# A change to a kernel

A Trainium2 kernel in Tile. Each change is traced through the code before it is run; then its result is given, and at the end why.

## The kernel

This version passes the check below. Parts that the changes do not touch are left out, as marked.

~~~python
import math
from contextlib import ExitStack, nullcontext
import concourse.bass as bass
import concourse.tile as tile
from concourse import mybir
from concourse.bass import ds
from concourse.masks import make_identity
from concourse._compat import with_exitstack
F32 = mybir.dt.float32
I32 = mybir.dt.int32
AF = mybir.ActivationFunctionType
ALU = mybir.AluOpType
AX = mybir.AxisListType
DVE = mybir.EngineType.DVE
SP = mybir.EngineType.SP
PSUM = bass.MemoryType.PSUM
DRAM = bass.MemoryType.DRAM
P = 128
F = 32
T = 5
G = 25
W = 64
U = 5
V = 16
EPS_LN = 1e-5
COMBOS = [(0, 0, 0), (0, 1, 1), (1, 0, 1), (1, 1, 0), (1, 1, 1), (2, 1, 1)]
def split(n):
    p = max(d for d in range(1, P + 1) if n % d == 0)
    return p, n // p
@with_exitstack
def kernel_body(
    ctx: ExitStack,
    tc: tile.TileContext,
    x_in: bass.AP,
# ... lines 35 to 41 left out
    w0: bass.AP,
    w1: bass.AP,
    l2_g: bass.AP,
    l2_mu: bass.AP,
    l2_sigma: bass.AP,
    l2_root: bass.AP,
    l2_bias: bass.AP,
    l3_w1: bass.AP,
# ... lines 50 to 55 left out
):
    nc = tc.nc
    N = x_in.shape[0]
    NG = src_t.shape[0]
    GT = G * T
    NS = NG * G
    SE = T * P
    PB, NB = split(N)
    PQ, RQ = split(NS)
    const = ctx.enter_context(tc.tile_pool(name="const", bufs=1))
    dram = ctx.enter_context(tc.tile_pool(name="dram", bufs=1, space=DRAM))
    ident = const.tile([P, P], F32, name="ident")
    make_identity(nc, ident)
    iota_s = const.tile([P, W], F32, name="iota_s")
# ... lines 70 to 72 left out
    psc = ctx.enter_context(tc.tile_pool(name="psc", bufs=1, space=PSUM))
    consts = psc.tile([P, W + P], F32, name="consts")
    iota_w, before_p = consts[:, 0:W], consts[:, W : W + P]
    nc.vector.tensor_copy(iota_w, iota_s)
    past = const.tile([P, 1], F32, name="past")
# ... lines 78 to 80 left out
    before = const.tile([P, P], F32, name="before")
# ... lines 82 to 92 left out
    eps_ln = const.tile([P, 1], F32, name="eps_ln")
    nc.vector.memset(eps_ln, EPS_LN)
    base_i = const.tile([1, NS], I32, name="base_i")
    src_all = const.tile([P, NG, GT], I32, name="src_all")
    rel_all = const.tile([P, NG, GT], F32, name="rel_all")
    wins_i = const.tile([1, NG], I32, name="wins_i")
    wide_i = const.tile([1, 1], I32, name="wide_i")
    nc.sync.dma_start(src_all, src_t.rearrange("n p g -> p n g"))
    with tc.tile_pool(name="pre", bufs=1) as pre:
        low_d = dram.tile([NS], F32, name="low_d")
        win_d = dram.tile([NS], I32, name="win_d")
        low = pre.tile([PQ, RQ], F32, name="low")
        low_i = pre.tile([PQ, RQ], I32, name="low_i")
        high_i = pre.tile([PQ, RQ], I32, name="high_i")
        dst_v = dst_n.rearrange("(q r e) -> q r e", r=RQ, e=SE)
        d_i = pre.tile([PQ, RQ, SE], I32, name="d_i")
# ... lines 109 to 112 left out
        span = pre.tile([PQ, RQ], I32, name="span")
        nc.vector.tensor_tensor(span, high_i, low_i, ALU.subtract)
        win = pre.tile([PQ, RQ], I32, name="win")
# ... lines 116 to 121 left out
        base_bc = pre.tile([P, NS], F32, name="base_bc")
        nc.sync.dma_start(base_bc, low_row.to_broadcast([P, NS]))
        nc.vector.tensor_copy(base_i, base_bc[0:1, :])
        dst_all = pre.tile([P, NG, GT], I32, name="dst_all")
# ... lines 126 to 132 left out
        win_row = pre.tile([1, NG, G], I32, name="win_row")
        nc.sync.dma_start(win_row, win_d.rearrange("(a n g) -> a n g", a=1, g=G))
        win_f = pre.tile([1, NG], F32, name="win_f")
        nc.vector.tensor_reduce(win_f, win_row, AX.X, ALU.max)
        nc.vector.tensor_scalar(wins_i, win_f, 1.0, None, op0=ALU.max)
        wide = pre.tile([1, 1], F32, name="wide")
        nc.vector.tensor_reduce(wide, win_f, AX.X, ALU.max)
        nc.vector.tensor_scalar(wide_i, wide, 1.0, None, op0=ALU.min)
    NT = NG * GT
    NM = N // 2
    PT, RT = split(NT)
    rel_d = dram.tile([NT * P], F32, name="rel_d")
    pair_d = dram.tile([NT], I32, name="pair_d")
    over_i = const.tile([1, 1], I32, name="over_i")
    more_i = const.tile([1, NG], I32, name="more_i")
    nid = const.tile([P, 2], F32, name="nid")
    with tc.tile_pool(name="pre1", bufs=1) as pre:
        mw_d = dram.tile([NT], F32, name="mw_d")
        t_i = pre.tile([PT, RT, P], I32, name="t_i")
        nc.sync.dma_start(t_i, dst_n.rearrange("(q r e) -> q r e", r=RT, e=P))
        pair = pre.tile([PT, RT], I32, name="pair")
        even = pre.tile([PT, RT], I32, name="even")
        top = pre.tile([PT, RT], I32, name="top")
        nc.vector.tensor_reduce(even, t_i, AX.X, ALU.min)
        nc.vector.tensor_reduce(top, t_i, AX.X, ALU.max)
        nc.vector.tensor_scalar(pair, even, 1, None, op0=ALU.logical_shift_right)
        nc.vector.tensor_scalar(even, pair, 1, None, op0=ALU.logical_shift_left)
        nc.sync.dma_start(pair_d.rearrange("(q r) -> q r", r=RT), pair)
        rel_p = pre.tile([PT, RT, P], F32, name="rel_p")
        nc.vector.tensor_tensor(
            rel_p, t_i, even[:, :, None].to_broadcast([PT, RT, P]), ALU.subtract
        )
        nc.sync.dma_start(rel_d.rearrange("(q r e) -> q r e", r=RT, e=P), rel_p)
        nc.vector.tensor_tensor(top, top, even, ALU.subtract)
        nc.vector.tensor_scalar(top, top, int(math.log2(V)), None, op0=ALU.logical_shift_right)
        mw = pre.tile([PT, RT], F32, name="mw")
        nc.vector.tensor_copy(mw, top)
        nc.sync.dma_start(mw_d.rearrange("(q r) -> q r", r=RT), mw)
        mw_row = pre.tile([1, NG, GT], F32, name="mw_row")
        nc.sync.dma_start(mw_row, mw_d.rearrange("(a n g) -> a n g", a=1, g=GT))
        more = pre.tile([1, NG], F32, name="more")
        nc.vector.tensor_reduce(more, mw_row, AX.X, ALU.max)
        over = pre.tile([1, 1], F32, name="over")
        nc.vector.tensor_reduce(over, more, AX.X, ALU.max)
        nc.vector.tensor_scalar(over_i, over, 1.0, None, op0=ALU.min)
        nc.vector.tensor_scalar(more_i, more, 1.0, None, op0=ALU.max)
        pid = pre.tile([P, 1], I32, name="pid")
        nc.gpsimd.iota(pid, pattern=[[0, 1]], base=0, channel_multiplier=1)
        nc.vector.tensor_scalar(pid, pid, 4, None, op0=ALU.logical_shift_right)
        for h in range(2):
            nc.vector.tensor_scalar(
                nid[:, h : h + 1], pid, 2.0, float(h), op0=ALU.mult, op1=ALU.add
            )
    wc0 = const.tile([P, 2, F], F32, name="wc0")
    wc1 = const.tile([F, 16, F], F32, name="wc1")
    nc.sync.dma_start(wc1, w1.rearrange("a b i o -> i (a b) o"))
    wc2 = const.tile([97, F + 1], F32, name="wc2")
    nc.vector.memset(wc2, 0.0)
    for k in range(3):
        nc.sync.dma_start(wc2[k * F : (k + 1) * F, 0:F], l2_g[:, k * F : (k + 1) * F])
    nc.vector.memset(wc2[96:97, F : F + 1], 1.0)
    root = const.tile([F, F], F32, name="root")
    nc.sync.dma_start(root, l2_root)
    bias_bc = const.tile([P, F], F32, name="bias_bc")
    nc.sync.dma_start(bias_bc, l2_bias.rearrange("(a o) -> a o", a=1).to_broadcast([P, F]))
    mu_bc = const.tile([P, 6], F32, name="mu_bc")
    nc.sync.dma_start(
        mu_bc, l2_mu.rearrange("k d -> (k d)").rearrange("(a o) -> a o", a=1).to_broadcast([P, 6])
    )
    isg_bc = const.tile([P, 6], F32, name="isg_bc")
# ... lines 203 to 206 left out
    nc.vector.tensor_tensor(isg_bc, isg_bc, isg_bc, ALU.mult)
    nc.vector.tensor_scalar(isg_bc, isg_bc, 1e-15, None, op0=ALU.add)
    nc.vector.reciprocal(isg_bc, isg_bc)
    hw = const.tile([P, 1], F32, name="hw")
    hb = const.tile([P, 1], F32, name="hb")
# ... lines 212 to 214 left out
    wr = const.tile([P, 4, 8, 16], F32, name="wr")
    b2r = const.tile([P, 4, 8, 16], F32, name="b2r")
    dists = [const.tile([P, 3, P], F32, name=f"dist{i}") for i in range(2)]
    for d in dists:
        nc.vector.memset(d, 0.0)
    wc3 = const.tile([80, F], F32, name="wc3")
    nc.vector.memset(wc3, 0.0)
    nc.sync.dma_start(wc3[0:8, 0:8], ident[0:8, 0:8])
    for f in range(3):
        nc.sync.dma_start(wc3[8 + 24 * f : 32 + 24 * f, 8:F], ident[0:24, 0:24])
    cent = const.tile([P, 4], F32, name="cent")
    for k in range(4):
        nc.vector.memset(cent[:, k : k + 1], -1.0 + 2.0 * k / 3.0)
    with (
        tc.tile_pool(name="wpre", bufs=1) as wpre,
        tc.tile_pool(name="wps", bufs=2, space=PSUM) as wps,
    ):
        rows = wpre.tile([8, 248], F32, name="rows")
        nc.sync.dma_start(rows, cg_rows)
        coef = wpre.tile([P, 2, 6, 3], F32, name="coef")
        nc.sync.dma_start(coef, cg_coef.rearrange("c p i k -> p c i k"))
        wm = wpre.tile([8, 6, 8], F32, name="wm")
        nc.sync.dma_start(wm, w0.rearrange("i m o -> m i o"))
        nc.vector.memset(wc0, 0.0)
        for c, n in ((0, 124), (1, 124)):
            pw = wps.tile([P, 6, 8], F32, name="pw")
# ... lines 241 to 247 left out
            we = wpre.tile([P, 6, 8], F32, name="we")
# ... lines 249 to 255 left out
        w2s = wpre.tile([P, 384], F32, name="w2s")
        b2s = wpre.tile([P, 384], F32, name="b2s")
# ... lines 258 to 262 left out
        ca = 0.5 / math.sqrt(math.pi)
        c0 = ca / math.sqrt(3.0)
        c1 = 1.0 / math.sqrt(8.0 * math.pi)
        c2 = 1.0 / math.sqrt(24.0 * math.pi)
        tmp = wpre.tile([P, 8, 8], F32, name="tmp")
        for w, r in ((w2s, wr), (b2s, b2r)):
# ... lines 269 to 274 left out
            nc.vector.scalar_tensor_tensor(
                r[:, 0, :, 8:16], r11[:, 0], n1 * c0, tmp, op0=ALU.mult, op1=ALU.add
            )
            nc.vector.tensor_scalar(tmp, r11[:, 2], -n1 * c2, None, op0=ALU.mult)
            for o in (1, 2):
                nc.vector.tensor_scalar(r[:, o, :, 0:8], r11[:, 1], n1 * c1, None, op0=ALU.mult)
                nc.vector.scalar_tensor_tensor(
                    r[:, o, :, 8:16], r11[:, 0], n1 * c0, tmp, op0=ALU.mult, op1=ALU.add
                )
            nc.vector.tensor_scalar(r[:, 3, :, 0:8], r00, n0 * ca, None, op0=ALU.mult)
            nc.vector.tensor_scalar(r[:, 3, :, 8:16], r01, n0 * ca, None, op0=ALU.mult)
    nodes = ctx.enter_context(tc.tile_pool(name="nodes", bufs=1))
    x_cur = nodes.tile([PB, NB, F], F32, name="x_cur")
    nc.sync.dma_start(x_cur, x_in.rearrange("(p c) f -> p c f", c=NB))
    src_c = nodes.tile([P, GT], I32, name="src_c")
    rel_c = nodes.tile([P, G, T], F32, name="rel_c")
    base_c = nodes.tile([1, G], I32, name="base_c")
    x_dram = [x_in, None] + [dram.tile([N, F], F32, name=f"x{i}") for i in (2, 3)]
    hot_d = dram.tile([NS, P, T, W], F32, name="hot_d")
    basis_d = dram.tile([NG, 16, GT, P], F32, name="basis_d")
    y_d = dram.tile([NM + 8, 16, 2 * F], F32, name="y_d")
    def edge_pass(layer, pools, acc, prepare, product, chunks, xg_psum=False):
        io, work, ps_agg, ps_x = pools
        nch = len(chunks)
        rows = chunks[0][1] - chunks[0][0]
        nc.vector.memset(acc, 0.0)
        def begin(i):
            src = io.tile([P, GT], I32, name="src")
            nc.vector.tensor_copy(src, src_all[:, ds(i, 1), :].rearrange("p a g -> p (a g)"))
            rel = io.tile([P, G, T], F32, name="rel")
            nc.vector.tensor_copy(
                rel.rearrange("p g t -> p (g t)"), rel_all[:, ds(i, 1), :].rearrange("p a g -> p (a g)")
            )
            base = io.tile([1, G], I32, name="base")
            nc.vector.tensor_copy(base, base_i[:, ds(i * G, G)])
            return src, rel, base, prepare(i)
        def gathered(s, begun):
            xg = work.tile([P, T, F], F32, name="xg", bufs=6)
            src = begun[0]
            for t in range(T):
                nc.gpsimd.indirect_dma_start(
                    out=xg[:, t, :],
                    out_offset=None,
                    in_=x_dram[layer],
                    in_offset=bass.IndirectOffsetOnAxis(
                        ap=src[:, s * T + t : s * T + t + 1], axis=0
                    ),
                )
            return xg
        def one_hot(i, s, begun, first):
            hot = work.tile([P, T, W], F32, name="hot", bufs=4)
            kept = hot_d[ds(i * G + s, 1)].rearrange("a p t w -> (a p) t w")
            if first and layer == 3:
                nc.sync.dma_start(hot, kept)
                return hot
            nc.vector.tensor_tensor(
                hot,
# ... lines 332 to 338 left out
        def aggregate(prod, hot):
            agg = ps_agg.tile([rows, nch, W], F32, name="agg")
            for c, (a, b) in enumerate(chunks):
                for t in range(T):
                    nc.tensor.matmul(
                        agg[:, c, :],
                        prod[:, t, a:b],
                        hot[:, t, :],
                        start=(t == 0),
                        stop=(t == T - 1),
                    )
            return agg
        def add_up(s, begun, agg, adds):
            with tc.issue_after(adds[-1].ins) if adds else nullcontext():
                at = nc.values_load(
                    begun[2][0:1, s : s + 1],
                    engines=[DVE],
                    min_val=0,
                    max_val=N,
                    skip_runtime_bounds_check_because="a target's index or N, by the min below",
                )
            cols = acc[:, :, ds(at, W)]
            adds.append(nc.vector.tensor_tensor(cols, cols, agg, ALU.add))
        def run(groups, first=True):
            adds = []
            for i, s, begun in groups:
                xg = gathered(s, begun)
                if xg_psum:
                    xp = ps_x.tile([P, T, F], F32, name="xp")
                    nc.scalar.copy(xp, xg)
                    xg = xp
                hot = one_hot(i, s, begun, first)
                prod = product(begun[3], i, s, xg)
                add_up(s, begun, aggregate(prod, hot), adds)
        def run_ahead(groups, first=True):
            front, radial, multiply, reduce = product
            groups = iter(groups)
            adds = []
            def begin_group(g):
                if g is None:
                    return None
                i, s, begun = g
                hot = one_hot(i, s, begun, first)
                st = front(begun[3], i, s, gathered(s, begun))
                return g, hot, st, radial(st)
# ... lines 384 to 396 left out
        def turns(j):
            begun = begin(j * U)
            for k in range(U):
                now = begun
                for s in range(G):
                    if s == G // 2 and k + 1 < U:
                        begun = begin(j * U + k + 1)
                    yield j * U + k, s, now
        with tc.For_i(0, NG // U, 1) as j:
            run(turns(j))
        wide = nc.values_load(
            wide_i[0:1, 0:1],
            min_val=0,
            max_val=1,
            skip_runtime_bounds_check_because="0 or 1, by the min above",
        )
        with tc.If(wide > 0):
            with tc.For_i(0, NG, 1) as i:
                src, rel, base, _ = begin(i)
                nc.vector.tensor_copy(rel_c, rel)
# ... lines 417 to 423 left out
                )
                with tc.For_i(0, n_win, 1):
                    nc.vector.tensor_scalar(rel_c, rel_c, float(W), None, op0=ALU.subtract)
                    nc.vector.tensor_scalar(
                        base_c, base_c, float(W), float(N), op0=ALU.add, op1=ALU.min
                    )
                    prep = prepare(i)
                    run([(i, s, (src_c, rel_c, base_c, prep)) for s in range(G)], first=False)
    def node_pass(layer, acc=None, weights=None):
        with (
            tc.tile_pool(name=f"np{layer}", bufs=1) as npool,
            tc.tile_pool(name=f"npb{layer}", bufs=2) as nbp,
            tc.tile_pool(name=f"nps{layer}", bufs=2, space=PSUM) as nps,
        ):
            rows = F + 1 if layer == 2 else F
            z = npool.tile([PB, NB, F], F32, name="z")
            if layer == 1:
                for t in range(T):
                    part = nbp.tile([PB, NB, F], F32, name="part")
                    nc.sync.dma_start(part, sums[t][0:N, :].rearrange("(p c) f -> p c f", c=NB))
                    nc.vector.tensor_tensor(z, z if t else x_cur, part, ALU.add)
            by = 10
            for b0 in range(0, 0 if layer == 1 else NB, by):
                pt = nps.tile([PB, by, rows], F32, name="pt")
                for c in range(by):
                    first = b0 + c
                    for ch, w in enumerate(weights):
                        nc.tensor.matmul(
                            pt[:, c, :],
                            acc[:, ch, first : first + (PB - 1) * NB + 1 : NB],
                            w,
                            start=(ch == 0),
                            stop=(ch == len(weights) - 1),
                        )
                zb, xb = z[:, b0 : b0 + by, :], x_cur[:, b0 : b0 + by, :]
                if layer != 2:
                    nc.vector.tensor_tensor(zb, xb, pt, ALU.add)
                    continue
                cnt = nbp.tile([PB, by, 1], F32, name="cnt")
                nc.vector.tensor_scalar(cnt, pt[:, :, F : F + 1], 1.0, None, op0=ALU.max)
                nc.vector.reciprocal(cnt, cnt)
                nc.vector.tensor_tensor(
                    zb, pt[:, :, 0:F], cnt.to_broadcast([PB, by, F]), ALU.mult
                )
                nc.vector.tensor_tensor(zb, zb, xb, ALU.add)
                nc.vector.tensor_tensor(
                    zb, zb, bias_bc[:PB, None, :].to_broadcast([PB, by, F]), ALU.add
                )
                pr = nps.tile([PB, by, F], F32, name="pr")
                for c in range(by):
                    px = nps.tile([F, PB], F32, name="px")
                    nc.tensor.transpose(px, xb[:, c, :], ident[:PB, :PB])
                    xT = nbp.tile([F, PB], F32, name="xT")
                    nc.scalar.copy(xT, px)
                    nc.tensor.matmul(pr[:, c, :], xT, root, start=True, stop=True)
                nc.vector.tensor_tensor(zb, zb, pr, ALU.add)
            m = npool.tile([PB, NB, 1], F32, name="m")
            nc.vector.tensor_reduce(m, z, AX.X, ALU.add)
            nc.vector.tensor_scalar(m, m, 1.0 / F, None, op0=ALU.mult)
            nc.vector.tensor_tensor(z, z, m.to_broadcast([PB, NB, F]), ALU.subtract)
            nc.vector.tensor_tensor(x_cur, z, z, ALU.mult)
            v = npool.tile([PB, NB, 1], F32, name="v")
            nc.vector.tensor_reduce(v, x_cur, AX.X, ALU.add)
            nc.scalar.activation(v, v, AF.Sqrt, bias=eps_ln[:PB], scale=1.0 / F)
            nc.vector.reciprocal(v, v)
            nc.vector.tensor_tensor(x_cur, z, v.to_broadcast([PB, NB, F]), ALU.mult)
            if layer:
                to = out if layer == 3 else x_dram[layer + 1]
                nc.sync.dma_start(to.rearrange("(p c) f -> p c f", c=NB), x_cur)
    def layer_pools(es, layer, agg_bufs=3, x_bufs=2):
        io = es.enter_context(tc.tile_pool(name=f"io{layer}", bufs=2))
        work = es.enter_context(tc.tile_pool(name=f"work{layer}", bufs=2))
        ps_agg = es.enter_context(tc.tile_pool(name=f"agg{layer}", bufs=agg_bufs, space=PSUM))
        ps_x = es.enter_context(tc.tile_pool(name=f"xp{layer}", bufs=x_bufs, space=PSUM)) if x_bufs else None
        return io, work, ps_agg, ps_x
    def sums_of(es, layer, rows, nch):
        pool = es.enter_context(tc.tile_pool(name=f"acc{layer}", bufs=1))
        return pool.tile([rows, nch, N + W], F32, name=f"acc{layer}")
    with ExitStack() as sums_es:
      acc0 = sums_of(sums_es, 0, 124, 2)
      with ExitStack() as es:
        pools = layer_pools(es, 0)
        io, work = pools[:2]
        ps_b = es.enter_context(tc.tile_pool(name="psb", bufs=1, space=PSUM))
        def basis_rows(i):
            u = io.tile([P, GT, 2], F32, name="u")
            nc.sync.dma_start(u, ea2_t[i])
            d = io.tile([P, GT * 2, 4], F32, name="d", bufs=1)
            nc.vector.tensor_tensor(
                d,
                u.rearrange("p e d -> p (e d)")[:, :, None].to_broadcast([P, GT * 2, 4]),
                cent[:, None, :].to_broadcast([P, GT * 2, 4]),
                ALU.subtract,
            )
            nc.scalar.activation(d, d, AF.Abs)
            nc.scalar.activation(d, d, AF.Relu, bias=1.0, scale=-1.5)
            d4 = d.rearrange("p (e d) k -> p e d k", d=2)
            basis = io.tile([P, GT * 16], F32, name="basis", bufs=1)
# ... lines 522 to 528 left out
            for b0 in range(0, GT, 32):
                pb = ps_b.tile([P, 4, P], F32, name="pb")
                bs = work.tile([P, 4, P], F32, name="bs", bufs=2)
                starts = range(b0, min(b0 + 32, GT), 8)
                nt = min(8, GT - starts[-1])
                for b, t0 in enumerate(starts):
                    n = min(8, GT - t0)
                    nc.tensor.transpose(
                        pb[: n * 16, b, :], basis[:, t0 * 16 : (t0 + n) * 16], ident
                    )
                if nt == 8:
                    nc.scalar.copy(bs[:, : len(starts)], pb[:, : len(starts)])
                else:
                    nc.scalar.copy(bs[:, : len(starts) - 1], pb[:, : len(starts) - 1])
                    nc.scalar.copy(bs[: nt * 16, len(starts) - 1], pb[: nt * 16, len(starts) - 1])
                for b, t0 in enumerate(starts):
                    n = min(8, GT - t0)
                    nc.sync.dma_start(rows_d[t0 : t0 + n], bs[: n * 16, b, :])
        def prepare0(i):
            sh = io.tile([P, GT, 9], F32, name="sh")
            nc.sync.dma_start(sh, sh_t[i])
            basis_rows(i)
            return sh
        def product0(sh, i, s, xg):
            prod = work.tile([P, T, 248], F32, name="prod")
# ... lines 554 to 565 left out
            )
            return prod
        edge_pass(0, pools, acc0, prepare0, product0, [(0, 124), (124, 248)], xg_psum=True)
      node_pass(0, acc0, [wc0[:124, 0, :], wc0[:124, 1, :]])
    sums = [dram.tile([N + P, F], F32, name=f"sums{t}") for t in range(T)]
    with ExitStack() as es:
        io = es.enter_context(tc.tile_pool(name="yio", bufs=2))
        ps_x = es.enter_context(tc.tile_pool(name="ypx", bufs=2, space=PSUM))
        ps_y = es.enter_context(tc.tile_pool(name="ypy", bufs=4, space=PSUM))
        zero = io.tile([P, NB * F], F32, name="zero", bufs=1)
        nc.vector.memset(zero, 0.0)
        for t in range(T):
            nc.sync.dma_start(sums[t][0:N, :].rearrange("(p c) f -> p (c f)", c=NB), zero[:PB])
            nc.sync.dma_start(sums[t][N : N + P, :], zero[:, 0:F])
        nc.sync.dma_start(y_d[NM : NM + 8].rearrange("m k f -> (m k) f"), zero[:, 0 : 2 * F])
        by = 4
        for b0 in range(0, NB, by):
            px = ps_x.tile([F, by, P], F32, name="px")
            for c in range(by):
                nc.tensor.transpose(px[:, c, :PB], x_cur[:, b0 + c, :], ident[:PB, :PB])
            xT = io.tile([F, by, P], F32, name="xT")
            nc.scalar.copy(xT[:, :, :PB], px[:, :, :PB])
            ys = io.tile([PB, by // 2, 16, 2, F], F32, name="ys")
            for c in range(by):
                y = ps_y.tile([PB, 16, F], F32, name="y")
                nc.tensor.matmul(
                    y.rearrange("p k o -> p (k o)"),
                    xT[:, c, :PB],
                    wc1.rearrange("i k o -> i (k o)"),
                    start=True,
                    stop=True,
                )
                copy = nc.scalar.copy if c % 2 else nc.vector.tensor_copy
                copy(ys[:, c // 2, :, c % 2, :], y)
            nc.sync.dma_start(
                y_d[0:NM].rearrange("(p q) k f -> p q (k f)", q=NB // 2)[
                    :, b0 // 2 : (b0 + by) // 2, :
                ],
                ys.rearrange("p q k h o -> p q (k h o)"),
            )
    with ExitStack() as es:
        io = es.enter_context(tc.tile_pool(name="io1", bufs=2))
        one = es.enter_context(tc.tile_pool(name="one1", bufs=1))
        work = es.enter_context(tc.tile_pool(name="work1", bufs=2))
        ps_e = es.enter_context(tc.tile_pool(name="pse", bufs=2, space=PSUM))
        ps_m = es.enter_context(tc.tile_pool(name="psm", bufs=2, space=PSUM))
        ps_s = es.enter_context(tc.tile_pool(name="pss", bufs=1, space=PSUM))
        ps_r = es.enter_context(tc.tile_pool(name="psr1", bufs=1, space=PSUM))
        def load_pairs(i, to):
            nc.sync.dma_start(to, pair_d[ds(i * GT, GT)].rearrange("(a t) -> a t", a=1))
        def turn1(i, pairs, ids):
            src_f = ps_s.tile([P, G, T], F32, name="src_f")
# ... lines 618 to 620 left out
            spare = io.tile([P, G, T], F32, name="spare")
            nc.vector.tensor_tensor(
                spare, past[:, None, :].to_broadcast([P, G, T]), src_f, ALU.subtract
            )
            for s in range(G):
                e0 = i * (G * SE) + s * SE
                def spread(of):
                    return of[ds(e0, SE)].rearrange("(a e) -> a e", a=1).to_broadcast([P, SE])
                bas = work.tile([P, T, P], F32, name="bas", bufs=3)
                nc.sync.dma_start(
# ... lines 631 to 635 left out
                rel = work.tile([P, T, P], F32, name="rel", bufs=3)
                nc.sync.dma_start(rel.rearrange("p t e -> p (t e)"), spread(rel_d))
                rel_p = ps_r.tile([P, T, P], F32, name="rel_p")
                nc.scalar.copy(rel_p, rel)
                bm = work.tile([P, 2, T, P], F32, name="bm")
                for h in range(2):
# ... lines 642 to 644 left out
                yw = work.tile([P, T, 2 * F], F32, name="yw", bufs=4)
# ... lines 646 to 656 left out
                pe = ps_e.tile([P, T, F], F32, name="pe")
# ... lines 658 to 666 left out
                msg = work.tile([P, T, F], F32, name="msg", bufs=3)
                nc.scalar.copy(msg, pe)
                row = work.tile([P, T, P], I32, name="row", bufs=3)
                nc.sync.dma_start(row.rearrange("p t e -> p (t e)"), spread(src_n))
                same = work.tile([P, T, P], F32, name="same", bufs=3)
# ... lines 672 to 674 left out
                dup = work.tile([P, T, P], F32, name="dup")
# ... lines 676 to 678 left out
                later = work.tile([P, T], F32, name="later")
                nc.vector.tensor_reduce(later, dup, AX.X, ALU.max)
                to_f = work.tile([P, T], F32, name="to_f")
                nc.vector.tensor_tensor(to_f, later, spare[:, s, :], ALU.mult)
                to = work.tile([P, T], I32, name="to", bufs=4)
                nc.vector.tensor_tensor(to, to_f, src_f[:, s, :], ALU.add)
                pm = ps_m.tile([P, T, F], F32, name="pm")
                for t in range(T):
                    nc.tensor.matmul(pm[:, t, :], same[:, t, :], msg[:, t, :], start=True, stop=True)
                add = work.tile([P, T, F], F32, name="add", bufs=4)
                nc.scalar.copy(add, pm)
                for t in range(T):
                    nc.gpsimd.indirect_dma_start(
                        out=sums[t],
                        out_offset=bass.IndirectOffsetOnAxis(ap=to[:, t : t + 1], axis=0),
                        in_=add[:, t, :],
                        in_offset=None,
                        compute_op=ALU.add,
                    )
        with tc.For_i(0, NG // U, 1) as j:
            for k in range(U):
                i = j * U + k
                pairs = io.tile([1, GT], I32, name="pairs")
                load_pairs(i, pairs)
                turn1(i, pairs, nid)
        over = nc.values_load(
            over_i[0:1, 0:1],
            min_val=0,
            max_val=1,
            skip_runtime_bounds_check_because="0 or 1, by the min above",
        )
        pairs_c = one.tile([1, GT], I32, name="pairs_c")
        nid_c = one.tile([P, 2], F32, name="nid_c")
        with tc.If(over > 0):
            with tc.For_i(0, NG, 1) as i:
                load_pairs(i, pairs_c)
                nc.vector.tensor_copy(nid_c, nid)
# ... lines 716 to 720 left out
                )
                with tc.For_i(0, n_more, 1):
                    nc.vector.tensor_scalar(
                        pairs_c, pairs_c, float(V // 2), float(NM), op0=ALU.add, op1=ALU.min
                    )
                    nc.vector.tensor_scalar(nid_c, nid_c, float(V), None, op0=ALU.add)
                    turn1(i, pairs_c, nid_c)
    node_pass(1)
    with ExitStack() as sums_es:
      acc2 = sums_of(sums_es, 2, 97, 1)
      with ExitStack() as es:
        pools = layer_pools(es, 2)
        io, work = pools[:2]
        one = es.enter_context(tc.tile_pool(name="one2", bufs=1))
        prods = [one.tile([P, T, 97], F32, name=f"prod{i}") for i in range(3)]
        for prod in prods:
            nc.vector.memset(prod[:, :, 96:97], 1.0)
        def prepare2(i):
            u = io.tile([P, GT, 2], F32, name="u")
            nc.sync.dma_start(u, ea2_t[i])
            d = io.tile([P, GT, 3, 2], F32, name="d")
            nc.vector.tensor_tensor(
                d,
                u[:, :, None, :].to_broadcast([P, GT, 3, 2]),
                mu_bc.rearrange("p (k d) -> p k d", d=2)[:, None, :, :].to_broadcast([P, GT, 3, 2]),
                ALU.subtract,
            )
            nc.vector.tensor_tensor(d, d, d, ALU.mult)
            nc.vector.tensor_tensor(
                d,
                d,
                isg_bc.rearrange("p (k d) -> p k d", d=2)[:, None, :, :].to_broadcast([P, GT, 3, 2]),
                ALU.mult,
            )
            gauss = io.tile([P, GT, 3], F32, name="gauss")
            nc.vector.tensor_reduce(gauss, d, AX.X, ALU.add)
            nc.scalar.activation(gauss, gauss, AF.Exp, scale=-0.5)
            return gauss
        def product2(gauss, i, s, xg):
            prod = prods[s % 3]
            nc.vector.tensor_tensor(
                prod[:, :, 0:96].rearrange("p t (k f) -> p t k f", f=F),
                gauss[:, s * T : (s + 1) * T, :, None].to_broadcast([P, T, 3, F]),
                xg[:, :, None, :].to_broadcast([P, T, 3, F]),
                ALU.mult,
            )
            return prod
        edge_pass(2, pools, acc2, prepare2, product2, [(0, 97)], xg_psum=True)
      node_pass(2, acc2, [wc2])
    with ExitStack() as sums_es:
      acc3 = sums_of(sums_es, 3, 80, 1)
      with ExitStack() as es:
        pools = layer_pools(es, 3, agg_bufs=1, x_bufs=0)
        io, work = pools[:2]
        ps_r = es.enter_context(tc.tile_pool(name="psr", bufs=3, space=PSUM))
        batches = [(t, min(t + 2, T)) for t in range(0, T, 2)]
        for _ in range(3):
            pr = ps_r.tile([P, 2, 512], F32, name="pr")
            for k in range(2):
                nc.tensor.matmul(
                    pr[:, k, :],
                    ident[0:64, :],
                    wr[0:64].rearrange("h o u j -> h (o u j)"),
                    start=True,
                    stop=True,
                )
        def prepare3(i):
            sh = io.tile([P, GT, 9], F32, name="sh")
            nc.sync.dma_start(sh, sh_t[i])
            rv = sh[:, :, 1:4]
            sq = io.tile([P, GT, 3], F32, name="sq", bufs=1)
            nc.vector.tensor_tensor(sq, rv, rv, ALU.mult)
            nr = io.tile([P, GT, 1], F32, name="nr", bufs=1)
            nc.vector.tensor_reduce(nr, sq, AX.X, ALU.add)
            nc.scalar.activation(nr, nr, AF.Sqrt)
            nc.vector.reciprocal(nr, nr)
            fr = io.tile([P, GT, 3, 3], F32, name="fr")
            e2, e1, q = (fr[:, :, k, :] for k in range(3))
            nc.vector.tensor_tensor(q[:, :, 0:2], rv[:, :, 1:3], nr.to_broadcast([P, GT, 2]), ALU.mult)
            nc.vector.tensor_tensor(q[:, :, 2:3], rv[:, :, 0:1], nr, ALU.mult)
            ns = io.tile([P, GT, 1], F32, name="ns", bufs=1)
            nc.vector.tensor_scalar(ns, q[:, :, 2:3], 0.0, -2.0, op0=ALU.is_ge, op1=ALU.mult)
            nc.vector.tensor_scalar(ns, ns, 1.0, None, op0=ALU.add)
            g = io.tile([P, GT, 1], F32, name="g", bufs=1)
            nc.vector.tensor_tensor(g, q[:, :, 2:3], ns, ALU.subtract)
            nc.vector.reciprocal(g, g)
            m = io.tile([P, GT, 3], F32, name="m", bufs=1)
            nc.vector.tensor_tensor(m[:, :, 0:2], q[:, :, 0:2], g.to_broadcast([P, GT, 2]), ALU.mult)
# ... lines 809 to 821 left out
        def front3(fr, i, s, xg):
# ... lines 823 to 830 left out
            h = work.tile([P, 3, P], F32, name="h", bufs=3)
# ... lines 832 to 834 left out
            tv = work.tile([P, T, 3, 8, 3], F32, name="tv")
# ... lines 836 to 839 left out
            fa = work.tile([P, T, 4, 16], F32, name="fa", bufs=3)
# ... lines 841 to 850 left out
        def radial3(st):
            h = st[0]
            prs = []
            for a, b in batches:
                pr = ps_r.tile([P, 2, 512], F32, name="pr")
# ... lines 856 to 870 left out
        def multiply3(st, prs):
            fa = st[2].rearrange("p t o j -> p (t o) j")
            big = work.tile([P, T * 4, 8, 16], F32, name="big")
            for (a, b), pr in zip(batches, prs):
                nc.vector.tensor_tensor(
                    big[:, a * 4 : b * 4],
                    pr[:, : b - a, :].rearrange("p t (o u j) -> p (t o) u j", u=8, j=16),
                    fa[:, a * 4 : b * 4, None, :].to_broadcast([P, (b - a) * 4, 8, 16]),
                    ALU.mult,
                )
            return big
        def reduce3(st, big):
            frs = st[1]
            msg = work.tile([P, T, 104], F32, name="msg", bufs=3)
# ... lines 885 to 917 left out
    def qmat(l):
        q = np.zeros((2 * l + 1, 2 * l + 1), dtype=np.complex128)
        for m in range(-l, 0):
            q[l + m, l + abs(m)] = 1 / np.sqrt(2)
            q[l + m, l - abs(m)] = -1j / np.sqrt(2)
        q[l, l] = 1.0
        for m in range(1, l + 1):
            q[l + m, l + abs(m)] = (-1) ** m / np.sqrt(2)
            q[l + m, l - abs(m)] = 1j * (-1) ** m / np.sqrt(2)
        return (-1j) ** l * q
# ... lines 928 to 936 left out
    rows = np.zeros((8, 248), np.float32)
# ... lines 938 to 942 left out
        rows[m, r] = 1.0
# ... lines 944 to 947 left out
def kernel(**inputs):
# ... lines 949 to 954 left out
    def by_tile(v):
        v = v.reshape(turns, G * T, P, *v.shape[1:])
        return np.ascontiguousarray(np.swapaxes(v, 1, 2))
    rows, coef = _layer0_tables()
# ... lines 959 to 985 left out
    args = [
        nc.dram_tensor(k, v.shape, mybir.dt.from_np(v.dtype), kind="ExternalInput").ap()
        for k, v in arrays.items()
    ]
    args.append(nc.dram_tensor("out_0", (n_nodes, F), F32, kind="ExternalOutput").ap())
# ... lines 991 to 995 left out
~~~

## The check

Each version is built for the chip and then run in the instruction-level simulator with its race detector on. The run must end, and the outputs must be finite and agree with the reference within bounds. A version can fail by a data race, a semaphore race, a deadlock, NaN or inf, wrong values, a read of memory that it has not written, or a refusal by the build. The simulator fills memory that was never written with NaN and refuses most reads of bytes that still belong to an earlier tile. Tile gives a tile its slot at its first write; tiles of one tag take their slots in the order in which the code first writes them, while other ready work may be reordered; a deadlock over slots is found when the kernel is built.

## Change 1, to the kernel above

~~~diff
--- before.py
+++ after.py
@@ -21,6 +21,8 @@
 G = 25
 W = 64
 U = 5
+Q = 4
+BN = 16
 V = 16
 EPS_LN = 1e-5
 COMBOS = [(0, 0, 0), (0, 1, 1), (1, 0, 1), (1, 1, 0), (1, 1, 1), (2, 1, 1)]
@@ -184,15 +186,14 @@
                 nid[:, h : h + 1], pid, 2.0, float(h), op0=ALU.mult, op1=ALU.add
             )
     wc0 = const.tile([P, 2, F], F32, name="wc0")
-    wc1 = const.tile([F, 16, F], F32, name="wc1")
-    nc.sync.dma_start(wc1, w1.rearrange("a b i o -> i (a b) o"))
-    wc2 = const.tile([97, F + 1], F32, name="wc2")
-    nc.vector.memset(wc2, 0.0)
+    wc1 = const.tile([Q * F, 16, F], F32, name="wc1")
+    root = const.tile([Q * F, F], F32, name="root")
+    for c in range(Q):
+        nc.scalar.dma_start(wc1[c * F : (c + 1) * F], w1.rearrange("a b i o -> i (a b) o"))
+        nc.scalar.dma_start(root[c * F : (c + 1) * F], l2_root)
+    wc2 = const.tile([96, F], F32, name="wc2")
     for k in range(3):
-        nc.sync.dma_start(wc2[k * F : (k + 1) * F, 0:F], l2_g[:, k * F : (k + 1) * F])
-    nc.vector.memset(wc2[96:97, F : F + 1], 1.0)
-    root = const.tile([F, F], F32, name="root")
-    nc.sync.dma_start(root, l2_root)
+        nc.sync.dma_start(wc2[k * F : (k + 1) * F, :], l2_g[:, k * F : (k + 1) * F])
     bias_bc = const.tile([P, F], F32, name="bias_bc")
     nc.sync.dma_start(bias_bc, l2_bias.rearrange("(a o) -> a o", a=1).to_broadcast([P, F]))
     mu_bc = const.tile([P, 6], F32, name="mu_bc")
@@ -293,6 +294,18 @@
     hot_d = dram.tile([NS, P, T, W], F32, name="hot_d")
     basis_d = dram.tile([NG, 16, GT, P], F32, name="basis_d")
     y_d = dram.tile([NM + 8, 16, 2 * F], F32, name="y_d")
+    sums = [dram.tile([N + P, F], F32, name=f"sums{t}") for t in range(T)]
+    zero = nodes.tile([P, Q * F], F32, name="zero")
+    nc.vector.memset(zero, 0.0)
+    for t in range(T):
+        nc.scalar.dma_start(
+            sums[t][0:N, :].rearrange("(p r c) f -> p r (c f)", p=PB, c=Q),
+            zero[:PB, None, :].to_broadcast([PB, NB // Q, Q * F]),
+        )
+        nc.scalar.dma_start(sums[t][N : N + P, :], zero[:, 0:F])
+    nc.scalar.dma_start(
+        y_d[NM : NM + 8].rearrange("m (r k) f -> (m r) (k f)", k=2), zero[: 8 * 8, :]
+    )
     def edge_pass(layer, pools, acc, prepare, product, chunks, xg_psum=False):
         io, work, ps_agg, ps_x = pools
         nch = len(chunks)
@@ -429,67 +442,82 @@
                     )
                     prep = prepare(i)
                     run([(i, s, (src_c, rel_c, base_c, prep)) for s in range(G)], first=False)
-    def node_pass(layer, acc=None, weights=None):
+    def by_rows(ps, sb, cols, name):
+        px = ps.tile([Q * F, P], F32, name=f"px_{name}")
+        nc.tensor.transpose(
+            px[:, :PB], cols.rearrange("p c f -> p (c f)"), ident[:PB, :PB]
+        )
+        xT = sb.tile([Q * F, P], F32, name=f"xT_{name}")
+        nc.scalar.copy(xT[:, :PB], px[:, :PB])
+        return xT
+    def node_pass(layer, acc=None, weights=None, own=None, more=None, bufs=2):
         with (
             tc.tile_pool(name=f"np{layer}", bufs=1) as npool,
-            tc.tile_pool(name=f"npb{layer}", bufs=2) as nbp,
+            tc.tile_pool(name=f"npb{layer}", bufs=bufs) as nbp,
             tc.tile_pool(name=f"nps{layer}", bufs=2, space=PSUM) as nps,
+            tc.tile_pool(name=f"npz{layer}", bufs=1, space=PSUM) as npz,
         ):
-            rows = F + 1 if layer == 2 else F
-            z = npool.tile([PB, NB, F], F32, name="z")
-            if layer == 1:
-                for t in range(T):
-                    part = nbp.tile([PB, NB, F], F32, name="part")
-                    nc.sync.dma_start(part, sums[t][0:N, :].rearrange("(p c) f -> p c f", c=NB))
-                    nc.vector.tensor_tensor(z, z if t else x_cur, part, ALU.add)
-            by = 10
-            for b0 in range(0, 0 if layer == 1 else NB, by):
-                pt = nps.tile([PB, by, rows], F32, name="pt")
-                for c in range(by):
-                    first = b0 + c
-                    for ch, w in enumerate(weights):
-                        nc.tensor.matmul(
-                            pt[:, c, :],
-                            acc[:, ch, first : first + (PB - 1) * NB + 1 : NB],
-                            w,
-                            start=(ch == 0),
-                            stop=(ch == len(weights) - 1),
+            if layer == 2:
+                cnt = npool.tile([PB, NB, 1], F32, name="cnt")
+                nc.sync.dma_start(
+                    cnt.rearrange("p c a -> p (c a)"),
+                    acc[96:97, 0, 0:N].rearrange("a (p c) -> a p c", c=NB),
+                )
+                nc.vector.tensor_scalar(cnt, cnt, 1.0, None, op0=ALU.max)
+                nc.vector.reciprocal(cnt, cnt)
+            for b0 in range(0, NB, BN):
+                b1 = min(b0 + BN, NB)
+                n = b1 - b0
+                xb = x_cur[:, b0:b1, :]
+                z = nbp.tile([PB, BN, F], F32, name="z")[:, :n, :]
+                if layer == 1:
+                    for t in range(T):
+                        part = nbp.tile([PB, BN, F], F32, name="part", bufs=2 * T)[:, :n, :]
+                        queue = nc.scalar if t % 2 else nc.sync
+                        queue.dma_start(
+                            part, sums[t][0:N, :].rearrange("(p c) f -> p c f", c=NB)[:, b0:b1, :]
                         )
-                zb, xb = z[:, b0 : b0 + by, :], x_cur[:, b0 : b0 + by, :]
-                if layer != 2:
-                    nc.vector.tensor_tensor(zb, xb, pt, ALU.add)
-                    continue
-                cnt = nbp.tile([PB, by, 1], F32, name="cnt")
-                nc.vector.tensor_scalar(cnt, pt[:, :, F : F + 1], 1.0, None, op0=ALU.max)
-                nc.vector.reciprocal(cnt, cnt)
-                nc.vector.tensor_tensor(
-                    zb, pt[:, :, 0:F], cnt.to_broadcast([PB, by, F]), ALU.mult
-                )
-                nc.vector.tensor_tensor(zb, zb, xb, ALU.add)
-                nc.vector.tensor_tensor(
-                    zb, zb, bias_bc[:PB, None, :].to_broadcast([PB, by, F]), ALU.add
-                )
-                pr = nps.tile([PB, by, F], F32, name="pr")
-                for c in range(by):
-                    px = nps.tile([F, PB], F32, name="px")
-                    nc.tensor.transpose(px, xb[:, c, :], ident[:PB, :PB])
-                    xT = nbp.tile([F, PB], F32, name="xT")
-                    nc.scalar.copy(xT, px)
-                    nc.tensor.matmul(pr[:, c, :], xT, root, start=True, stop=True)
-                nc.vector.tensor_tensor(zb, zb, pr, ALU.add)
-            m = npool.tile([PB, NB, 1], F32, name="m")
-            nc.vector.tensor_reduce(m, z, AX.X, ALU.add)
-            nc.vector.tensor_scalar(m, m, 1.0 / F, None, op0=ALU.mult)
-            nc.vector.tensor_tensor(z, z, m.to_broadcast([PB, NB, F]), ALU.subtract)
-            nc.vector.tensor_tensor(x_cur, z, z, ALU.mult)
-            v = npool.tile([PB, NB, 1], F32, name="v")
-            nc.vector.tensor_reduce(v, x_cur, AX.X, ALU.add)
-            nc.scalar.activation(v, v, AF.Sqrt, bias=eps_ln[:PB], scale=1.0 / F)
-            nc.vector.reciprocal(v, v)
-            nc.vector.tensor_tensor(x_cur, z, v.to_broadcast([PB, NB, F]), ALU.mult)
-            if layer:
-                to = out if layer == 3 else x_dram[layer + 1]
-                nc.sync.dma_start(to.rearrange("(p c) f -> p c f", c=NB), x_cur)
+                        nc.vector.tensor_tensor(z, z if t else xb, part, ALU.add)
+                else:
+                    pz = npz.tile([PB, BN // Q, P], F32, name="pz")
+                    for q in range(n // Q):
+                        ps = nps.tile([P, P], F32, name="ps")
+                        for ch, w in enumerate(weights):
+                            for c in range(Q):
+                                at = b0 + q * Q + c
+                                nc.tensor.matmul(
+                                    ps[c * F : (c + 1) * F, :PB],
+                                    w,
+                                    acc[: w.shape[0], ch, at : at + (PB - 1) * NB + 1 : NB],
+                                    start=(ch == 0),
+                                    stop=(ch == len(weights) - 1),
+                                )
+                        sT = nbp.tile([P, P], F32, name="sT")
+                        nc.scalar.copy(sT[:, :PB], ps[:, :PB])
+                        nc.tensor.transpose(pz[:, q, :], sT[:, :PB], ident)
+                    pz = pz[:, : n // Q, :].rearrange("p q (c f) -> p (q c) f", f=F)
+                    if layer == 2:
+                        nc.vector.tensor_tensor(
+                            z, pz, cnt[:, b0:b1, :].to_broadcast([PB, n, F]), ALU.mult
+                        )
+                        nc.vector.tensor_tensor(z, z, own[:, b0:b1, :], ALU.add)
+                    else:
+                        nc.vector.tensor_tensor(z, xb, pz, ALU.add)
+                m = nbp.tile([PB, BN, 1], F32, name="m")[:, :n, :]
+                nc.vector.tensor_reduce(m, z, AX.X, ALU.add)
+                nc.vector.tensor_scalar(m, m, 1.0 / F, None, op0=ALU.mult)
+                nc.vector.tensor_tensor(z, z, m.to_broadcast([PB, n, F]), ALU.subtract)
+                nc.vector.tensor_tensor(xb, z, z, ALU.mult)
+                v = nbp.tile([PB, BN, 1], F32, name="v")[:, :n, :]
+                nc.vector.tensor_reduce(v, xb, AX.X, ALU.add)
+                nc.scalar.activation(v, v, AF.Sqrt, bias=eps_ln[:PB], scale=1.0 / F)
+                nc.vector.reciprocal(v, v)
+                nc.vector.tensor_tensor(xb, z, v.to_broadcast([PB, n, F]), ALU.mult)
+                if layer:
+                    to = out if layer == 3 else x_dram[layer + 1]
+                    nc.sync.dma_start(to.rearrange("(p c) f -> p c f", c=NB)[:, b0:b1, :], xb)
+                if more:
+                    more(b0, b1)
     def layer_pools(es, layer, agg_bufs=3, x_bufs=2):
         io = es.enter_context(tc.tile_pool(name=f"io{layer}", bufs=2))
         work = es.enter_context(tc.tile_pool(name=f"work{layer}", bufs=2))
@@ -566,43 +594,34 @@
             )
             return prod
         edge_pass(0, pools, acc0, prepare0, product0, [(0, 124), (124, 248)], xg_psum=True)
-      node_pass(0, acc0, [wc0[:124, 0, :], wc0[:124, 1, :]])
-    sums = [dram.tile([N + P, F], F32, name=f"sums{t}") for t in range(T)]
-    with ExitStack() as es:
-        io = es.enter_context(tc.tile_pool(name="yio", bufs=2))
-        ps_x = es.enter_context(tc.tile_pool(name="ypx", bufs=2, space=PSUM))
-        ps_y = es.enter_context(tc.tile_pool(name="ypy", bufs=4, space=PSUM))
-        zero = io.tile([P, NB * F], F32, name="zero", bufs=1)
-        nc.vector.memset(zero, 0.0)
-        for t in range(T):
-            nc.sync.dma_start(sums[t][0:N, :].rearrange("(p c) f -> p (c f)", c=NB), zero[:PB])
-            nc.sync.dma_start(sums[t][N : N + P, :], zero[:, 0:F])
-        nc.sync.dma_start(y_d[NM : NM + 8].rearrange("m k f -> (m k) f"), zero[:, 0 : 2 * F])
-        by = 4
-        for b0 in range(0, NB, by):
-            px = ps_x.tile([F, by, P], F32, name="px")
-            for c in range(by):
-                nc.tensor.transpose(px[:, c, :PB], x_cur[:, b0 + c, :], ident[:PB, :PB])
-            xT = io.tile([F, by, P], F32, name="xT")
-            nc.scalar.copy(xT[:, :, :PB], px[:, :, :PB])
-            ys = io.tile([PB, by // 2, 16, 2, F], F32, name="ys")
-            for c in range(by):
-                y = ps_y.tile([PB, 16, F], F32, name="y")
-                nc.tensor.matmul(
-                    y.rearrange("p k o -> p (k o)"),
-                    xT[:, c, :PB],
-                    wc1.rearrange("i k o -> i (k o)"),
-                    start=True,
-                    stop=True,
-                )
-                copy = nc.scalar.copy if c % 2 else nc.vector.tensor_copy
-                copy(ys[:, c // 2, :, c % 2, :], y)
-            nc.sync.dma_start(
-                y_d[0:NM].rearrange("(p q) k f -> p q (k f)", q=NB // 2)[
-                    :, b0 // 2 : (b0 + by) // 2, :
-                ],
-                ys.rearrange("p q k h o -> p q (k h o)"),
-            )
+      with (
+          tc.tile_pool(name="yio", bufs=4) as yio,
+          tc.tile_pool(name="ypx", bufs=1, space=PSUM) as ypx,
+          tc.tile_pool(name="ypy", bufs=3, space=PSUM) as ypy,
+      ):
+          def table(b0, b1):
+              for c0 in range(b0, b1, Q):
+                  xT = by_rows(ypx, yio, x_cur[:, c0 : c0 + Q, :], "y")
+                  ys = yio.tile([PB, Q // 2, 16, 2, F], F32, name="ys")
+                  for c in range(Q):
+                      y = ypy.tile([PB, 16, F], F32, name="y")
+                      nc.tensor.matmul(
+                          y.rearrange("p k o -> p (k o)"),
+                          xT[c * F : (c + 1) * F, :PB],
+                          wc1[c * F : (c + 1) * F].rearrange("i k o -> i (k o)"),
+                          start=True,
+                          stop=True,
+                      )
+                      copy = nc.scalar.copy if c % 2 else nc.vector.tensor_copy
+                      copy(ys[:, c // 2, :, c % 2, :], y)
+                  queue = nc.scalar if c0 % (2 * Q) else nc.sync
+                  queue.dma_start(
+                      y_d[0:NM].rearrange("(p q) k f -> p q (k f)", q=NB // 2)[
+                          :, c0 // 2 : (c0 + Q) // 2, :
+                      ],
+                      ys.rearrange("p q k h o -> p q (k h o)"),
+                  )
+          node_pass(0, acc0, [wc0[:124, 0, :], wc0[:124, 1, :]], more=table)
     with ExitStack() as es:
         io = es.enter_context(tc.tile_pool(name="io1", bufs=2))
         one = es.enter_context(tc.tile_pool(name="one1", bufs=1))
@@ -728,6 +747,7 @@
     node_pass(1)
     with ExitStack() as sums_es:
       acc2 = sums_of(sums_es, 2, 97, 1)
+      own = sums_es.enter_context(tc.tile_pool(name="own", bufs=1)).tile([PB, NB, F], F32, name="own")
       with ExitStack() as es:
         pools = layer_pools(es, 2)
         io, work = pools[:2]
@@ -735,6 +755,23 @@
         prods = [one.tile([P, T, 97], F32, name=f"prod{i}") for i in range(3)]
         for prod in prods:
             nc.vector.memset(prod[:, :, 96:97], 1.0)
+        with tc.tile_pool(name="ownp", bufs=1, space=PSUM) as ownp:
+            for c0 in range(0, NB, Q):
+                xT = by_rows(ownp, io, x_cur[:, c0 : c0 + Q, :], "own")
+                pr = ownp.tile([PB, Q, F], F32, name="pr")
+                for c in range(Q):
+                    nc.tensor.matmul(
+                        pr[:, c, :],
+                        xT[c * F : (c + 1) * F, :PB],
+                        root[c * F : (c + 1) * F],
+                        start=True,
+                        stop=True,
+                    )
+                to = own[:, c0 : c0 + Q, :]
+                nc.vector.tensor_tensor(to, x_cur[:, c0 : c0 + Q, :], pr, ALU.add)
+                nc.vector.tensor_tensor(
+                    to, to, bias_bc[:PB, None, :].to_broadcast([PB, Q, F]), ALU.add
+                )
         def prepare2(i):
             u = io.tile([P, GT, 2], F32, name="u")
             nc.sync.dma_start(u, ea2_t[i])
@@ -766,7 +803,7 @@
             )
             return prod
         edge_pass(2, pools, acc2, prepare2, product2, [(0, 97)], xg_psum=True)
-      node_pass(2, acc2, [wc2])
+      node_pass(2, acc2, [wc2], own=own)
     with ExitStack() as sums_es:
       acc3 = sums_of(sums_es, 3, 80, 1)
       with ExitStack() as es:
~~~

### Trace

1. Hunks in order.
- `Q = 4`, `BN = 16` are added.
- `wc1` becomes [128,16,32] and `root` [128,32], four copies each by ScalarE-queue DMA. `wc2` becomes [96,32], without memset or count column.
- `sums`, `zero` [128,128] and the zeroing DMAs move ahead of `edge_pass`.
- `by_rows` is new. `node_pass` works in blocks of 16 with PSUM pools `nps` (tag `ps`, 2 bufs) and `npz` (tag `pz`, 1 buf), and `cnt` comes by DMA from `acc` row 96.
- The y table becomes `table`, called inside `node_pass(0)`, with pools `yio` (4 bufs), `ypx` (1), `ypy` (3).
- `own` [PB,NB,32] is added in layer 2, filled through PSUM pool `ownp` (tags `px_own`, `pr`), and passed to `node_pass(2)`.

2. Shapes. The old loops step `NB` by 10 and by 4 with no tail, so `NB` is a multiple of 20. `N` is not printed; PB=125, NB=80 serves as the example. Blocks run 0:16 to 64:80. With NB=20 the tail is n=4. `n // Q` is exact in every case.

3. PSUM in layer 0's node pass. `consts` is 192×4 = 768 B, 1 bank. `ypx` is 512 B, 1 bank. `ypy` is 2048 B ×3, 3 banks. `nps` takes 2 banks. `pz` is 4×128×4 = 2048 B, 1 bank. The total is 1+1+3+2+1 = 8, which fits exactly. The edge pools in `es` are closed by then.

4. PSUM in layer 2 while `ownp` is open. `consts` 1, `agg2` 256 B ×3 = 3 banks, `xp2` 640 B ×2 = 2 banks, `ownp` two tags = 2 banks. The total is again 8. Later node passes need 1+2+1 = 4.

5. SBUF. `acc0` is 2×(N+64)×4 B, about 80 KiB at N=10000, and `yio` adds 4×8 KiB for `ys` plus 2 KiB. The 10 KiB `z` is gone. `wc1` keeps 2 KiB per partition. The full total cannot be formed without N and NG; the edge work pools are closed at this point, so growth looks affordable.

6. Zeroing. `zero[:PB, None, :]` is broadcast as a source over NB/4 rows of 128 floats, and each destination element is named once. `y_d[NM:NM+8]` viewed `m (r k) f -> (m r) (k f)` is [64,128], matching `zero[:64]`. `memset(zero)` precedes all reads. Tile tracks `sums` and `y_d` as pool tiles, so the scatter-adds of layer 1 wait on these DMAs. The tail rows do not overlap `y_d[0:NM]`.

7. Can the interleaved accumulation in `ps` lose a sum? In layer 0, ch=0 issues four `start=True` matmuls to partitions 0:32, 32:64, 64:96, 96:128 of one bank, then ch=1 accumulates. The Trainium skill, "PSUM — Partial Sum Buffer", states that a first matmul clears the written-bits only on the quadrants it writes, so groups in different quadrants are independent. Each c owns one quadrant. These are column tiles: operands start at partition 0 and the outputs are disjoint partitions. The sums survive.

8. Shapes of that path. lhsT `w` is [124,32], [96,32] or [80,32], and rhs is `acc[:w.shape[0], ch, at::NB]` with PB columns, so the output is [32,PB]. Last trip: at=79, final column 79+124×80 = 9999 < N. `sT[:, :PB]` reads only written columns. The transpose gives `pz[:, q, :]` [PB,128], where column c×32+f is node b0+4q+c, as the rearrange `p (q c) f` expects. Transposes into `pz` overwrite and never accumulate. All use row tile 0.

9. `cnt`. Row 96 of `acc2` sums `prod[:, :, 96:97]`=1 times `hot`, which is the count that the old `wc2` column extracted. The source has dim 0 of size 1 on partition 96, later dims stay inside that row, and node p×NB+c lands at `cnt[p,c]`. `acc` was memset in `edge_pass`. The value is right; whether the builder pairs a [1,PB,NB] source with a [PB,NB] destination is not settled by the printed lines.

10. In-place `xb`. A block reads and writes only `x_cur[:, b0:b1]`, `acc` is separate, and `table(b0,b1)` reads `x_cur` after the last write of that block. In layer 1, `part` has 10 slots for 5 tiles per block, each released by its add. No slot cycle arises: `xT_y`, `ys` and `y` are each consumed before the next is needed.

11. `table` matmuls. `xT[c*32:(c+1)*32]` and `wc1[c*32:(c+1)*32]` start at the same partition, 0/32/64/96, so these are four row tiles. Each writes its own `y` tile. With 3 bufs, c=3 reuses the bank of an earlier `y` tile only after the release that follows the copy out of it, and that copy waits on that tile's matmul. Different row tiles never meet in one bank here. The `y_d` index c0//2 matches the old one.

12. `own` matmuls. Trip c0=0: `pr = ownp.tile([PB, Q, F])` is 512 B, one bank. The loop issues
`matmul(pr[:, c, :], xT[c*F:(c+1)*F, :PB], root[c*F:(c+1)*F])` for c=0..3. Operands start at partitions 0, 32, 64, 96 with K=32, so the row tiles are (0,0), (32,0), (64,0), (96,0). Every output covers partitions 0:PB, the same quadrants, at byte offsets 0, 128, 256, 384 of one bank.

13. Does anything separate those four writes? All four depend on the same `xT` copy and on `root`, so they are ready together. They write disjoint columns and no other engine touches `pr` between them. Tile gives two TensorE instructions queue order only. The Trainium skill, "TensorE: Matmul & The Clock Gate", states that matmuls in distinct row groups run concurrently, starting a few nanoseconds apart. The Trainium skill, "PSUM — Partial Sum Buffer", states that different row tiles may not access one bank at once without software synchronisation, and measured a collision from 4 fp32 columns up; here there are 32. The old `pr[:, c, :]` matmuls all ran from partition 0, one row tile, where queue order sufficed. This is an unordered PSUM bank conflict, on the first trip and on every later one.

14. Remaining values. `own = x_cur + pr + bias` reads `x_cur` after `node_pass(1)` and before `node_pass(2)` rewrites it, and `z = pz×cnt + own` equals the old sum. The repeated `start=True` in `pr` clears bits only, and nothing accumulates there. The layer 3 call of `node_pass` is left out; the new parameters have defaults.

15. Weighing. PSUM fits at exactly 8 banks twice, and layers 0 and 1 trace clean. A build refusal over the `cnt` DMA shape or SBUF space is possible but not shown. The four row-tile matmuls into the single bank of `pr` have nothing but queue order between them on every schedule. The forecast is a PSUM bank conflict at the start of layer 2, reported as a data race.

Verdict before the run: it fails with a data race (chance of passing: 14 in 100).

### Result

The version failed with a data race.

~~~text
PsumBankConflict: PSUM bank conflict (core 0): PE WRITE(pr_19573) and the earlier PE WRITE(pr_19573) both use PSUM bank 7, partitions 0-31, and nothing orders them: the earlier instruction is PE instruction #16379 and engine PE is only synchronized with PE instructions through #16378. PSUM collision: two Tensor Engine matmuls from different row tiles (stationary operands at SBUF partitions 0 and 32, tiling mode 32x128) write the same PSUM bank quadrant (partitions 0-124 and 0-124) without ordering. The PE array runs different row tiles of one tiling mode concurrently; on trn2 this is NRT error 1004 (PSUM_COLLISION) at 4 or more fp32 columns per matmul and silently wrong sums at 1-2 columns.
Prior Instruction I-19574 :  PE Matmult wait:S[Activation_49]>=758 out=[dt.float32@pr_19573_set:[[128, 125], [1, 32]]] in=[dt.float32@root_163_set:[[32, 32], [1, 32]], dt.float32@xT_own_19571_set:[[128, 32], [1, 125]]] start_tensor_calc=True stop_tensor_calc=True tile_size=(32, 128) tile_position=(0, 0) 
Current Instruction I-19575 :  PE Matmult out=[dt.float32@pr_19573_set+32:[[128, 125], [1, 32]]] in=[dt.float32@root_163_set+1024:[[32, 32], [1, 32]], dt.float32@xT_own_19571_set+4096:[[128, 32], [1, 125]]] start_tensor_calc=True stop_tensor_calc=True tile_size=(32, 128) tile_position=(32, 0) 
~~~

## Trying a fix

Steps 12 and 13 found it: the message's two PE writes to `pr_19573`, bank 7, stationary partitions 0 and 32, are trips c=0 and c=1. A repair must order each row tile's use of the bank; the add that empties `pr` can, without a ninth bank.

~~~diff
--- before.py
+++ after.py
@@ -759,8 +759,8 @@
             for c0 in range(0, NB, Q):
                 xT = by_rows(ownp, io, x_cur[:, c0 : c0 + Q, :], "own")
-                pr = ownp.tile([PB, Q, F], F32, name="pr")
                 for c in range(Q):
+                    pr = ownp.tile([PB, F], F32, name="pr")
                     nc.tensor.matmul(
-                        pr[:, c, :],
+                        pr,
                         xT[c * F : (c + 1) * F, :PB],
                         root[c * F : (c + 1) * F],
@@ -768,6 +768,8 @@
                         stop=True,
                     )
+                    nc.vector.tensor_tensor(
+                        own[:, c0 + c, :], x_cur[:, c0 + c, :], pr, ALU.add
+                    )
                 to = own[:, c0 : c0 + Q, :]
-                nc.vector.tensor_tensor(to, x_cur[:, c0 : c0 + Q, :], pr, ALU.add)
                 nc.vector.tensor_tensor(
                     to, to, bias_bc[:PB, None, :].to_broadcast([PB, Q, F]), ALU.add
~~~

Each `pr` takes the single slot of its tag only after the previous tile's VectorE add, which waits for that tile's matmul, so no two row tiles meet in the bank. PSUM stays at 8 banks, and every add precedes the next first write, so no slot cycle arises. Layer 2's `cnt` DMA, its node pass and layer 3's blocks had not yet run and may hide a second fault; that is the main risk. Chance of passing: 86 in 100.

The patched version passed the check.

The run bears out the ordered reuse of `pr` and the fit in 8 banks, and the outputs agreed with the reference; no chip run was made. The patch cures the fault and gives up overlap among the four matmuls and the single wide add. "A repair must order each row tile's use of the bank" is too narrow: a bank per row tile would also do, with the block run from pools of its own that are closed before `layer_pools(es, 2)`.

## Why change 1 failed

The rule comes from the message and from the pages cited in step 13: different row tiles of one tiling mode may not write one bank's quadrants at once, and queue order does not separate them. With 32 fp32 columns per matmul, a chip would raise error 1004 too (not run). Before the change, `xT` and `root` started at partition 0, so the matmuls packed into `pr` shared a single row tile.

The trace in hindsight. Steps 12 and 13 decided it, with the right cause. Step 5 leaves out that the old `z` is replaced by two slots of 16×32×4 B = 2 KiB each, and it does not count `own`. Step 2 took PB=125 as an example, which the message confirms; NB=80 stays unconfirmed. Step 14 rested on the left-out layer 3 call. The patched version passed, so the build accepted the `cnt` DMA, the SBUF total and the 8 banks, and the outputs agreed with the reference.

To carry over. When a change slices matmul operands at partitions 0, 32, 64 and 96, check which PSUM bank and partitions each output takes: different row tiles of one tiling mode writing the same quadrants of one bank need separate PSUM tiles, a wait or an explicit drain between them, operands that all start at one partition, or a single matmul, since TensorE queue order does not keep them apart.
